# A change to a kernel

A Trainium2 kernel in Tile. Each change is traced through the code before it is run; then its result is given, and at the end why.

## The inputs

From the reference program:

~~~python
kernel_name = 'mk_gps_d4_gnn_r8_c858e6'
~~~

The reference program's inputs, by name, type and shape:

~~~text
x: float32 [1250, 512]
src: int32 [21250]
dst: int32 [21250]
edge_attr_2: float32 [21250, 2]
edge_weight: float32 [21250]
L0_gnn_Wl: float32 [3, 512, 512]
L0_gnn_bl: float32 [3, 512]
L0_gnn_Wr: float32 [3, 512, 512]
L0_gnn_br: float32 [3, 512]
L0_gnn_We: float32 [3, 2, 512]
L0_gnn_att: float32 [3, 512]
L0_gnn_b_out: float32 [3, 512]
L0_gnn_gamma: float32 [3, 512]
L0_gnn_beta: float32 [3, 512]
L0_mix_W_qkv: float32 [512, 1536]
L0_mix_W_out: float32 [512, 512]
L0_mix_b_out: float32 [512]
L0_ffn_gate_w: float32 [1, 512, 8]
L0_ffn_experts: float32 [8, 512, 512]
L1_gnn_W1: float32 [512, 1024]
L1_gnn_att_src1: float32 [4, 256]
L1_gnn_att_dst1: float32 [4, 256]
L1_gnn_b1: float32 [1024]
L1_gnn_W2: float32 [1024, 1024]
L1_gnn_att_src2: float32 [4, 256]
L1_gnn_att_dst2: float32 [4, 256]
L1_gnn_b2: float32 [1024]
L1_gnn_fcW: float32 [1024, 512]
L1_gnn_fcb: float32 [512]
L1_mix_Wq: float32 [512, 512]
L1_mix_Wk: float32 [512, 512]
L1_mix_Wv: float32 [512, 512]
L1_mix_W1: float32 [512, 512]
L1_mix_W2: float32 [512, 512]
L1_ffn_gate_w: float32 [8, 512]
L1_ffn_gate_b: float32 [8]
L1_ffn_sw1: float32 [2, 256, 512]
L1_ffn_sb1: float32 [2, 256]
L1_ffn_sw2: float32 [2, 512, 256]
L1_ffn_sb2: float32 [2, 512]
L1_ffn_rw1: float32 [8, 256, 512]
L1_ffn_rb1: float32 [8, 256]
L1_ffn_rw2: float32 [8, 512, 256]
L1_ffn_rb2: float32 [8, 512]
L2_gnn_W_bases: float32 [512, 256]
L2_gnn_W_comb: float32 [512, 32]
L2_gnn_b_comb: float32 [32]
L2_gnn_conv_bias: float32 [512]
L2_gnn_W_res: float32 [512, 512]
L2_gnn_b_res: float32 [512]
L2_gnn_gamma: float32 [512]
L2_gnn_beta: float32 [512]
L2_mix_W_qkv: float32 [1536, 512]
L2_mix_W_out: float32 [512, 512]
L2_mix_b_out: float32 [512]
L2_ffn_rc_w1: float32 [512, 512, 3]
L2_ffn_rc_b1: float32 [512]
L2_ffn_rc_w2: float32 [10, 512, 3]
L2_ffn_rc_b2: float32 [10]
L2_ffn_sh_w1: float32 [256, 512, 9]
L2_ffn_sh_b1: float32 [256]
L2_ffn_sh_w2: float32 [512, 256, 1]
L2_ffn_sh_b2: float32 [512]
L2_ffn_e_w1: float32 [10, 512, 256]
L2_ffn_e_b1: float32 [10, 256]
L2_ffn_e_w2: float32 [10, 256, 512]
L2_ffn_e_b2: float32 [10, 512]
L2_ffn_ln_g: float32 [512]
L2_ffn_ln_b: float32 [512]
L3_gnn_W: float32 [512, 512]
L3_gnn_b: float32 [512]
L3_mix_w_qkv: float32 [1536, 512]
L3_mix_w_out: float32 [512, 512]
L3_mix_b_out: float32 [512]
L3_ffn_Wg: float32 [512, 32]
L3_ffn_W1: float32 [32, 512, 512]
L3_ffn_b1: float32 [32, 512]
L3_ffn_W2: float32 [32, 512, 512]
L3_ffn_b2: float32 [32, 512]
~~~

## The kernel

This version passes the check below. Parts that the changes do not touch are left out, as marked.

~~~python
from collections import deque
from contextlib import ExitStack, contextmanager
from itertools import islice
import numpy as np
import concourse.bacc as bacc
import concourse.bass as bass
import concourse.tile as tile
from concourse import mybir
from concourse.bass_utils import run_bass_kernel_spmd
F32 = mybir.dt.float32
F32R = mybir.dt.float32r
BF16 = mybir.dt.bfloat16
F16 = mybir.dt.float16
I32 = mybir.dt.int32
U32 = mybir.dt.uint32
U16 = mybir.dt.uint16
U8 = mybir.dt.uint8
AF = mybir.ActivationFunctionType
ALU = mybir.AluOpType
AX = mybir.AxisListType
N = 1250
D = 512
NT = 10
NP = NT * 128
LAST = N - (NT - 1) * 128
E = 21250
E2 = E + N
EC = 176
ED = 168
RT = 29
# ... lines 31 to 37 stand in the diff
BR = 120
WR = (NB - 1) * BN + BR
FG = 4 * NB - 1
FT = FG * GE
BW = 4 * 27
PAIRS = ((0, 6, 0), (6, 9, 1), (9, 16, 2))
QN = 27
QK = 3
QC = 2 * QK
QP = 32
SIGNS = 20
ROOM = 15 * 128
ROOM_LAST = 11 * 128
BIG = 2.0 ** 100
SLICES = ((0, 512), (512, 512), (1024, 256))
CSL = ((0, 417), (417, 417), (834, 416))
CAP = 98
def rows(t):
    return LAST if t == NT - 1 else 128
class Net:
    def __init__(self, ctx, tc, I):
        self.tc, self.nc, self.I = tc, tc.nc, I
        nc = self.nc
        self.const = ctx.enter_context(tc.tile_pool(name="const", bufs=1))
        self.dram = ctx.enter_context(
            tc.tile_pool(name="dram", bufs=1, space=bass.MemoryType.DRAM))
        self.sm = ctx.enter_context(tc.tile_pool(name="small", bufs=2))
        self.mv = self.const.tile([128, NT, 2], F32, name="mvx")
        self.rs = self.const.tile([128, NT], F32, name="rsx")
        self.known = set()
        self._evac = 0
        c = self.const
        self.x = c.tile([128, NT, D], F32, name="x")
        self.ones = c.tile([128, 128], F32, name="ones")
        nc.vector.memset(self.ones, 1.0)
        ji = c.tile([128, 128], F32, name="iota_free")
        nc.gpsimd.iota(ji, pattern=[[1, 128]], base=0, channel_multiplier=0,
                       allow_small_or_imprecise_dtypes=True)
        self.iota = ji
        pi = c.tile([128, 1], F32, name="iota_part")
        nc.gpsimd.iota(pi, pattern=[[0, 1]], base=0, channel_multiplier=1,
                       allow_small_or_imprecise_dtypes=True)
        self.part = pi
        self.ident = c.tile([128, 128], F32, name="ident")
        nc.vector.tensor_scalar(self.ident, ji, pi, None, op0=ALU.is_equal)
        self.identb = c.tile([128, 128], BF16, name="identb")
        nc.vector.tensor_copy(self.identb, self.ident)
        self.tri = c.tile([128, 128], F32, name="tri")
# ... lines 86 to 90 left out
        self.rin = self.dram.tile([RT * 128, D], F32, name="routed_in")
        self.rout = self.dram.tile([RT * 128, D], F32, name="routed_out")
        self.dummy = c.tile([128, NT], F32, name="dummy")
        nc.vector.memset(self.dummy, 0.0)
        nc.vector.tensor_scalar(self.dummy[:, NT - 1:NT], pi, float(LAST), None, op0=ALU.is_ge)
    @contextmanager
    def psum(self, mm=4, tp=4, more=0):
        with self.tc.tile_pool(name="psum", bufs=1, space=bass.MemoryType.PSUM) as self.ps:
# ... lines 99 to 101 left out
    def weights(self, w=4, b=5):
        with self.tc.tile_pool(name="weights", bufs=w) as self.wp, \
                self.tc.tile_pool(name="biases", bufs=b) as self.bp:
# ... lines 105 to 207 left out
    def gather(self, out, table, idx):
        self.nc.gpsimd.indirect_dma_start(
            out=out, out_offset=None, in_=table,
            in_offset=bass.IndirectOffsetOnAxis(ap=idx, axis=0),
            bounds_check=table.shape[0] - 1, oob_is_err=False)
# ... lines 213 to 222 left out
    def count_edges(self):
        nc, c = self.nc, self.const
        self.given = c.tile([128, NB], F32, name="given")
        self.before = c.tile([128, NB], F32, name="before")
        with self.tc.tile_pool(name="prep0", bufs=1, side="right") as t1:
# ... lines 228 to 239 left out
            signs = t1.tile([128, ED], F32, name="signs")
            ends = t1.tile([128, 3, NB], F32, name="ends")
            for q in range(3):
                nc.vector.tensor_scalar(ends[:, q, :], self.iota[:, :NB], -float(BN),
                                        0.5 - QN * (q + 1), op0=ALU.mult, op1=ALU.add)
            ends = ends.rearrange("p q b -> p (q b)")
            for i in range(SIGNS):
                nc.scalar.activation(signs, dst, AF.Sign, bias=ends[:, i:i + 1],
                                     accum_out=cnt[:, NB + 2 + i:NB + 3 + i])
            for i in range(SIGNS, 3 * NB):
                at = float(i % NB * BN + QN * (i // NB + 1))
                nc.vector.scalar_tensor_tensor(junk, dst, at, one, op0=ALU.is_ge, op1=ALU.mult,
                                               accum_out=cnt[:, NB + 2 + i:NB + 3 + i])
            for b in range(NB + 1):
                nc.vector.scalar_tensor_tensor(junk, dst, float(b * BN), one, op0=ALU.is_ge,
# ... lines 255 to 288 left out
    def prepare_edges(self):
# ... lines 290 to 293 left out
        self.srcI = c.tile([128, ng * GE], I32, name="srcI")
# ... lines 295 to 297 left out
        with self.tc.tile_pool(name="prep", bufs=1, side="right") as t1:
            start = t1.tile([128, NB], F32, name="start")
            if self.fast:
                nc.vector.tensor_scalar(start, self.iota[:, :NB], 4.0, None, op0=ALU.mult)
# ... lines 302 to 306 left out
    def place_edges(self, t1, start):
# ... lines 308 to 316 left out
        for i, x in enumerate((self.iota[:ng, :NB], start[:ng], self.given[:ng],
# ... lines 318 to 333 left out
        nc.gpsimd.iota(idx, pattern=[[1, n5]], base=0, channel_multiplier=0,
                       allow_small_or_imprecise_dtypes=True)
# ... lines 336 to 340 left out
        nc.vector.tensor_scalar(nodes, node, -1.0, float(N), op0=ALU.mult, op1=ALU.add)
# ... lines 342 to 351 left out
    def place_loops(self, t1, idx, node, nodes, place):
# ... lines 353 to 360 left out
        nc.vector.tensor_scalar(late, i, float(QP), None, op0=ALU.is_ge)
        for q in (2, 3):
            nc.vector.scalar_tensor_tensor(late, i, float(QP * q), late, op0=ALU.is_ge,
# ... lines 364 to 374 left out
    def place_groups(self, t1, start):
# ... lines 376 to 385 left out
        nc.vector.tensor_scalar(nt[:, NB - 1:], nt[:, NB - 1:], float(N - NB * BN), None,
# ... lines 387 to 394 left out
        nc.gpsimd.iota(ti, pattern=[[1, NG]], base=0, channel_multiplier=0,
                       allow_small_or_imprecise_dtypes=True)
        pm = t1.tile([128, 1], F32, name="pm")
        nc.vector.tensor_scalar(pm, self.part, float(BN), None, op0=ALU.is_ge)
# ... lines 399 to 409 left out
        for b in range(NB):
# ... lines 411 to 416 left out
            if b:
                nc.vector.scalar_tensor_tensor(block, ti, start[:, b:b + 1], block,
                                               op0=ALU.is_ge, op1=ALU.add)
# ... lines 420 to 426 left out
    def take_edges(self, t1, edgeI, node, m1, at):
# ... lines 428 to 450 left out
        self.local = self.dram.tile([NB, 4 * n5], BF16, name="local")
# ... lines 452 to 455 left out
    def sort_edges(self, t1, start):
        nc = self.nc
        tab = self.dram.tile([128 * T, 6], F32, name="edge_table")
        with self.tc.tile_pool(name="sort", bufs=1) as p:
# ... lines 460 to 480 left out
            for b in range(1, NB + 1):
                nc.vector.tensor_scalar(ge[:, b, :], dst, float(b * BN), None, op0=ALU.is_ge)
# ... lines 483 to 495 left out
            base = p.tile([128, NB], F32, name="base")
            nc.vector.tensor_scalar(base, start, 128.0 * GE, -1.0, op0=ALU.mult, op1=ALU.add)
            nc.vector.tensor_tensor(base, base, before, op=ALU.add)
# ... lines 499 to 501 left out
            for b in range(NB):
                nc.vector.scalar_tensor_tensor(tmp, inc[:, b, :], base[:, b:b + 1], eq[:, b, :],
# ... lines 504 to 521 left out
    def onehot_steps(self):
        nc = self.nc
        self.nbt = self.dram.tile([self.ng, BW if self.fast else 128, 128 * GE],
                                  U8 if self.fast else BF16, name="nbt")
        self.oht = self.dram.tile([self.ng, 128, 128 * GE], BF16, name="oht")
        self.stab = self.dram.tile([NP, 12], F32, name="stab")
        if self.fast:
            self.hbt = self.dram.tile([NB, 128, QC * 128], BF16, name="hbt")
            self.nbl = self.dram.tile([NB, BW, 128], U8, name="nbl")
        with self.tc.tile_pool(name="oh", bufs=2) as p, \
                self.tc.tile_pool(name="oh1", bufs=1) as p1:
# ... lines 533 to 543 left out
            for g in range(self.groups):
                ohb = p.tile([128, GE, 128], BF16, tag="ohb", name="ohb")
                nc.vector.tensor_tensor(
                    ohb, self.iota.unsqueeze(1).to_broadcast([128, GE, 128]),
# ... lines 548 to 550 left out
                if self.fast:
# ... lines 552 to 561 left out
                    if last:
                        new = p.tile([128, 12], F32, tag="acc", name="acc", bufs=3)
                        nc.vector.tensor_copy(new, m4)
                        self.store_block(nc.sync, self.stab, b, new)
# ... lines 566 to 585 left out
    def mark_rows(self, p, p1):
# ... lines 587 to 590 left out
        nc.vector.tensor_scalar(off, self.part, float(QP), None, op0=ALU.is_ge)
        for q in (2, 3):
            nc.vector.scalar_tensor_tensor(off, self.part, float(QP * q), off, op0=ALU.is_ge,
# ... lines 594 to 598 left out
        nc.vector.tensor_scalar(off, off, float(QN), -1000.0, op0=ALU.is_ge, op1=ALU.mult)
        nc.vector.tensor_tensor(row, row, off, op=ALU.add)
        two = p1.tile([128, 3], F32, name="two")
        nc.vector.tensor_scalar(two[:, 2:], self.part, 2.0 * QN, -2.0 * QN, op0=ALU.is_ge,
# ... lines 603 to 614 left out
        for b in range(NB):
            src = at.pop(b)
# ... lines 617 to 639 left out
    def mean_edges(self):
        nc = self.nc
        self.eat = self.dram.tile([10, self.ng * GE * 128], F32, name="eat")
        mtab = self.dram.tile([RUN + NP + RUN, 2], F32, name="mtab")
        with self.tc.tile_pool(name="mean", bufs=1) as p1:
# ... lines 645 to 669 left out
                at = 128 * GE - n
                parts = [(QP * q, QP * q + QP, QN * q) for q in range(4)] if self.fast else \
                    ((0, n, 0),)
                for lo, hi, m in parts:
                    one = p1.tile([self.ng, n], F32, tag="mgl", name="mgl")[:, :hi - lo]
                    nc.vector.tensor_tensor(one, mg[:, m:m + hi - lo, i], self.loops[:, lo:hi],
                                            op=ALU.mult)
                    nc.vector.tensor_tensor(f[:, at + lo:at + hi], f[:, at + lo:at + hi], one,
                                            op=ALU.add)
                hi = p1.tile([self.ng, 128 * GE], F32R, name="hi%d" % i)
                nc.scalar.copy(hi, f)
                lo = p1.tile([self.ng, 128 * GE], F32R, name="lo%d" % i)
                nc.vector.tensor_tensor(lo, f, hi.bitcast(F32), op=ALU.subtract)
                for j, x in enumerate((hi, hi, lo, lo)):
                    nc.sync.dma_start(self.eat[4 * i + j].rearrange("(g e) -> g e", g=self.ng),
                                      x.bitcast(F32))
            one = p1.tile([self.ng, 128 * GE], F32, name="one")
            nc.vector.memset(one, 1.0)
            for i in (8, 9):
                nc.sync.dma_start(self.eat[i].rearrange("(g e) -> g e", g=self.ng), one)
            self.turn_fields((2, 3))
    def count_steps(self):
        nc = self.nc
        p = self.count_pool
        wide = p.tile([128, NP], F16, tag="wide", name="wide", bufs=1)
        nc.gpsimd.iota(wide, pattern=[[1, NP]], base=0, channel_multiplier=0,
                       allow_small_or_imprecise_dtypes=True)
        acc = p.tile([128, NP], F32, tag="acc", name="acc", bufs=2)
        nc.vector.memset(acc, 0.0)
        for g in range(NG):
            ohb = p.tile([128, GE, 128], BF16, tag="ohb", name="ohb", bufs=3)
            nc.sync.dma_start(ohb.rearrange("p j e -> p (j e)"), self.oht[g])
            sums = []
            for i, (s, n) in enumerate(SLICES):
                sums.append((self.tp([128, n]) if i < 2 else self.mm([128, n]), s, n))
            for j in range(GE):
                ohs = p.tile([128, NP], BF16, tag="ohs", name="ohs", bufs=2)
                nc.vector.tensor_scalar(ohs, wide, self.rec[:, g * GE + j, 0:1], None,
                                        op0=ALU.is_equal)
                for m, s, n in sums:
                    nc.tensor.matmul(m, lhsT=ohb[:, j, :], rhs=ohs[:, s:s + n],
                                     start=j == 0, stop=j == GE - 1)
            new = p.tile([128, NP], F32, tag="acc", name="acc", bufs=2)
            for m, s, n in sums:
                nc.vector.scalar_tensor_tensor(new[:, s:s + n], acc[:, s:s + n],
                                               self.same[:, g:g + 1], m,
                                               op0=ALU.mult, op1=ALU.add)
# ... lines 717 to 722 stand in the diff
        wide = p.tile([128, N + 1], F16, tag="wide", name="wide")
        nc.gpsimd.iota(wide, pattern=[[1, N + 1]], base=-1, channel_multiplier=0,
                       allow_small_or_imprecise_dtypes=True)
        at = p.tile([128, self.ng * GE], F32, tag="at", name="at")
        nc.vector.tensor_scalar(at, self.rec[:, :, 0], -1.0, 0.5, op0=ALU.mult, op1=ALU.add)
# ... lines 728 to 739 stand in the diff
                nc.vector.tensor_scalar(o, wide, self.rec[:, t, 0:1], 2.0, op0=ALU.is_ge,
                                        op1=ALU.mult)
            elif signs:
                nc.scalar.activation(o, wide, AF.Sign, bias=at[:, t:t + 1])
            else:
                nc.vector.tensor_scalar(o, wide, self.rec[:, t, 0:1], None, op0=ALU.is_equal)
            made[i] = o
        for i in range(2):
            make(i)
        for i, (b, g, j) in enumerate(tiles):
            if i + 2 < len(tiles):
                make(i + 2)
            first = i == 0 or tiles[i - 1][0] != b
            last = i + 1 == len(tiles) or tiles[i + 1][0] != b
            if first:
                sums = [(self.more([128, n]), s, n) for s, n in slices]
            o = made.pop(i)
            for m, s, n in sums:
                nc.tensor.matmul(m, lhsT=hot[g][:, j, :], rhs=o[:, s:s + n], start=first,
                                 stop=last)
            if last:
                new = p.tile([128, NP], F16, tag="acc", name="acc")
                nc.vector.memset(new[:, N:], 0.0)
                if signs:
                    half = p.tile([128, N + 1], F32, tag="half", name="half")
                    for m, s, n in sums:
                        nc.scalar.activation(half[:, s:s + n], m, AF.Copy, scale=0.5)
                    nc.vector.tensor_tensor(new[:, :N], half[:, 1:], half[:, :N],
                                            op=ALU.subtract)
                else:
                    for m, s, n in sums:
                        c = s == 0
                        nc.scalar.copy(new[:, s - 1 + c:s - 1 + n], m[:, int(c):])
                self.store_block(nc.sync, self.ctab, b, new)
            yield
    def count(self, n=1):
        for _ in range(n):
            next(self.counting, None)
    def linear_attention_steps(self, xn, xT, w_qkv, w_out, b_out, qscale, finish, added=None,
                               need=None, ws=None):
        nc = self.nc
        HT = NT // 2
        def phi(out, psum):
            r = tmp.tile([128, D], F32, tag="r", name="r")
            nc.scalar.activation(r, psum, AF.Relu, scale=-1.0)
            nc.scalar.activation(r, r, AF.Exp, scale=-1.0)
            nc.vector.scalar_tensor_tensor(out, psum, 0.0, r, op0=ALU.max, op1=ALU.add)
        with self.tc.tile_pool(name="la", bufs=1) as p, \
                self.tc.tile_pool(name="latmp", bufs=2) as tmp:
# ... lines 789 to 840 left out
            for i in range(NT + 2):
# ... lines 842 to 858 left out
                if 1 <= i <= NT:
                    qT = tmp.tile([128, 4, 128], F32, tag="qT", name="qT")
                    self.transpose_tile(qT, Q.pop(i - 1))
                    QT[i - 1] = qT
                yield
                if i >= 2:
                    t = i - 2
                    self.add_to_x(t, self.nat(QT.pop(t), kvo, 0))
# ... lines 867 to 869 left out
    def gatv2(self, cur):
        nc, I = self.nc, self.I
        W = D + 1
        with self.tc.tile_pool(name="gat", bufs=3) as p, \
                self.tc.tile_pool(name="gatw", bufs=2) as pw:
            state = {}
            def prepare(k):
                L = {}
                L["tl"] = self.dram.tile([NP, W], F32, name="xl%d" % k)
                L["tr"] = self.dram.tile([WR + 8, 2, D], F32, name="xr%d" % k)
                L["H"] = self.dram.tile([NP, W], F32, name="h%d" % k)
# ... lines 881 to 933 left out
            def edges(L):
# ... lines 935 to 940 left out
                def load(g):
                    xl = p.tile([128, GE, W], F32, tag="xl", name="xl", bufs=6)
                    for j in range(GE):
                        t = g * GE + j
                        self.gather(xl[:, j, :], L["tl"][:, :], self.srcI[:, t:t + 1])
# ... lines 946 to 974 left out
                def logits(i):
                    g, j = divmod(i, GE)
                    d = G[g]
                    s = M.pop(i)
# ... lines 979 to 1025 left out
                def combine(g):
                    d = G.pop(g)
# ... lines 1028 to 1101 left out
    def store_block(self, engine, table, b, src):
        R = min(BN, NP - b * BN)
        for lo, hi in ((0, 96), (96, R)):
            engine.dma_start(table[b * BN + lo:b * BN + hi], src[lo:hi])
    def gat_vectors(self, k, pool):
        nc, I = self.nc, self.I
        L = {"k": k, "pool": pool}
        L["tl"] = self.dram.tile([NP, D + 1], F32, name="xl%d" % k)
        L["tr"] = self.dram.tile([NP + 16, 2, D], F32, name="xr%d" % k)
        L["ends"] = self.dram.tile([10, D], F32, name="xe%d" % k)
        L["vb"] = self.dram.tile([2, D], F32, name="vb%d" % k)
# ... lines 1113 to 1115 left out
    def gat_weights(self, L, p):
# ... lines 1117 to 1139 left out
        nc.vector.tensor_scalar(sign[:4], self.part[:4], 3.0, None, op0=ALU.is_ge)
# ... lines 1141 to 1215 left out
    def gatv2_fast(self, L, xtab):
        nc, I = self.nc, self.I
        with self.tc.tile_pool(name="gat", bufs=2) as p, self.weights(2, 1):
# ... lines 1219 to 1222 left out
            for k in range(3):
                otab = self.dram.tile([NP, D], F32, name="x%d" % (k + 1))
# ... lines 1225 to 1227 left out
    def gat_layer(self, L, p, xtab, otab, big):
# ... lines 1229 to 1252 left out
        def load(g):
# ... lines 1254 to 1256 left out
            for j in range(GE - plain):
                t = g * GE + j
                self.gather(xl[:, j, :], L["tl"][:, :], self.srcI[:, t:t + 1])
# ... lines 1260 to 1331 left out
        def logits(i):
            g, j = divmod(i, GE)
            d = G[g]
            s = M.pop(i)
# ... lines 1336 to 1342 left out
        def tiles(b):
# ... lines 1344 to 1411 left out
        def mix(b, k):
            def rows_of(t):
                return G[4 * b + t // GE]["xl"][:, t % GE, :D]
            def f():
# ... lines 1416 to 1418 left out
                n = tiles(b)
# ... lines 1420 to 1435 left out
        def finish(b):
            d = B.pop(b)
# ... lines 1438 to 1443 left out
            nc.vector.scalar_tensor_tensor(h, d["y"], r, cur.pop(b),
# ... lines 1445 to 1532 left out
        late.extend((1, f) for f in L.pop("rest", ()))
# ... lines 1534 to 1598 left out
    def run(self, fast):
# ... lines 1600 to 1602 left out
        with self.tc.tile_pool(name="arm", bufs=1) as self.arm:
# ... lines 1604 to 1622 left out
    def layer0_ffn_to_layer1_attn(self):
        fast = self.fast
        count_ctx = ExitStack()
        def count_pool():
            self.count_pool = count_ctx.enter_context(
                self.tc.tile_pool(name="count", bufs=1, side="right"))
        self.ctab = self.dram.tile([NP, NP], F16 if fast else F32, name="ctab")
        with self.tc.tile_pool(name="l1a", bufs=1) as p:
            xnT = p.tile([128, 4, NP], F32, name="xnT")
            with self.tc.tile_pool(name="l1b", bufs=1) as pb:
                xn = pb.tile([128, NT, D], F32, name="xn")
                with self.weights(), self.psum(3, 2, 3) if fast else self.psum():
                    count_pool()
                    self.counting = self.count_blocks(range(CB), True) if fast else iter(())
                    ws = self.layer0_ffn(xn, xnT)
                    self.count(NB * 16)
                    count_ctx.close()
                    count_pool()
                    if fast:
                        steps = islice(self.count_blocks(range(CB, NB), False), 3, None, 4)
# ... lines 1643 to 1648 left out
            with self.psum(2, 2, 4), self.tc.tile_pool(name="l1g", bufs=1, side="right") as pg:
                self.gat_dense(xnT, pg)
    def layer0_attn(self):
        nc, I = self.nc, self.I
        with self.tc.tile_pool(name="l0", bufs=1) as p:
            xn = p.tile([128, NT, D], F32, name="xn")
            with self.tc.tile_pool(name="edge", bufs=1, side="right") as pe:
# ... lines 1656 to 1658 left out
                with self.tc.tile_pool(name="l0t", bufs=1) as pt:
                    xnT = pt.tile([128, 4, NP], F32, name="xnT")
                    self.turn_fields(range(6))
                    nc.vector.tensor_copy(self.srcI, self.rec[:, :, 0])
# ... lines 1663 to 1665 left out
                        lambda o, d: nc.vector.tensor_scalar(o, d, 1e-6, None, op0=ALU.add))
                    for _ in self.onehot_steps():
                        next(steps, None)
                    self.mean_edges()
                    for _ in steps:
                        pass
            self.gatv2(xn)
    def layer0_attn_fast(self):
        nc, I = self.nc, self.I
        xtab = self.dram.tile([NP, D], F32, name="x0")
        with self.tc.tile_pool(name="gat0", bufs=1) as pv:
            self.gat_first(pv, xtab)
    def gat_first(self, pv, xtab):
        nc, I = self.nc, self.I
        L = self.gat_vectors(0, pv)
        with self.tc.tile_pool(name="l0", bufs=1) as p, \
                self.tc.tile_pool(name="l0tab", bufs=2) as pt:
            xn = p.tile([128, NT, D], F32, name="xn")
            xnT = p.tile([128, 4, NP], F32, name="xnT")
            with self.tc.tile_pool(name="edge", bufs=1, side="right") as pe, \
                    self.weights(), self.psum(4, 3, 1):
                self.edge_pool = pe
                for _ in self.gat_weights(L, pt):
                    pass
                self.prepare_edges()
                for t in range(NT):
                    self.ready(t)
                for t in range(NT):
                    self.norm_tile(t, xn[:, t, :])
                    nc.scalar.dma_start(xtab[t * 128:(t + 1) * 128, :], xn[:, t, :])
                    self.transpose_tile(xnT[:, :, t * 128:(t + 1) * 128], xn[:, t, :])
                self.turn_fields(range(6))
                nc.vector.tensor_copy(self.srcI, self.rec[:, :, 0])
                attention = self.linear_attention_steps(
                    xn, xnT, I["L0_mix_W_qkv"], I["L0_mix_W_out"], I["L0_mix_b_out"], 1.0,
                    lambda o, d: nc.vector.tensor_scalar(o, d, 1e-6, None, op0=ALU.add))
                next(attention)
                def steps():
                    for t in range(NT):
                        for i, f in enumerate(self.gat_tables(
                                L, pt, t, lambda c: xnT[:, c, t * 128:(t + 1) * 128],
                                self.mm)):
                            f()
                            if i % 5 == 4:
                                yield
                    yield from attention
                steps = steps()
                for i, _ in enumerate(self.onehot_steps()):
# ... lines 1714 to 1719 stand in the diff
        with self.psum(4, 2, 1):
            self.gatv2_fast(L, xtab)
    def load_x(self, src):
        nc = self.nc
        nc.vector.memset(self.x[:, NT - 1, :], 0.0)
        main = (NT - 1) * 128
        nc.sync.dma_start(self.x[:, :NT - 1, :],
                          src[:main, :].rearrange("(t p) d -> p t d", p=128))
        nc.sync.dma_start(self.x[:LAST, NT - 1, :], src[main:, :])
    def layer0_ffn(self, xn, xnT):
        nc, I = self.nc, self.I
        M = N // 8
        RM = NP // 8
        buf = self.buf
        obuf = self.dram.tile([8 * RM, D], F32, name="l0moe_out")
        with self.tc.tile_pool(name="l0f", bufs=1) as p, \
                self.tc.tile_pool(name="l0ft", bufs=2, side="right") as tmp:
            g1 = ExitStack()
            pg = g1.enter_context(self.tc.tile_pool(name="l0g", bufs=1))
            for t in range(NT):
                self.norm_tile(t, xn[:, t, :])
                self.transpose_tile(xnT[:, :, t * 128:(t + 1) * 128], xn[:, t, :])
                self.count(1)
            gw = pg.tile([128, 4, 8], F32, name="gw")
            nc.sync.dma_start(gw, I["L0_ffn_gate_w"][0].rearrange("(k p) n -> p k n", p=128))
            K = pg.tile([128, NT, 8], F32, name="K")
            nc.vector.memset(K[:, NT - 1, :], 0.0)
            for t in range(NT):
                r = rows(t)
                g = self.nat(xnT, gw, t, n=8)
                nc.vector.tensor_scalar(K[:r, t, :], g[:r], 1e-10, None, op0=ALU.max)
            for it in range(8):
                tot = self.tp([128, NT * 8])
                nc.tensor.matmul(tot, lhsT=self.ones, rhs=K.rearrange("p t e -> p (t e)"),
                                 start=True, stop=True)
                cs = tmp.tile([128, 8], F32, tag="cs", name="cs")
                nc.vector.tensor_reduce(cs, tot.rearrange("p (t e) -> p e t", e=8), AX.X, ALU.add)
                nc.vector.reciprocal(cs, cs)
                nc.vector.tensor_tensor(K, K, cs.unsqueeze(1).to_broadcast([128, NT, 8]),
                                        op=ALU.mult)
                rs = tmp.tile([128, NT], F32, tag="rsum", name="rsum")
                nc.vector.tensor_reduce(rs, K, AX.X, ALU.add)
                nc.vector.tensor_tensor(rs, rs, self.dummy, op=ALU.add)
# ... lines 1763 to 1769 stand in the diff
                nc.tensor.transpose(q, K[:, t, :], self.ident)
                nc.vector.tensor_copy(KT[:, t * 128:(t + 1) * 128], q)
            work = [KT[:, :N]]
            for i in range(2):
                w = pg.tile([8, N], F32, name="work%d" % i)
                work.append(w)
            cur = 0
            for i in range(0, M, 8):
                m8 = tmp.tile([8, 8], F32, tag="m8", name="m8")
                nc.vector.max(m8, work[cur])
                if M - i < 8:
                    nc.vector.memset(m8[:, M - i:], -1.0)
                nxt = 1 if cur != 1 else 2
# ... lines 1783 to 1789 stand in the diff
            nc.vector.scalar_tensor_tensor(sel[:, 0, :N], KT[:, :N], 0.5, sel[:, 1, :N],
                                           op0=ALU.is_gt, op1=ALU.mult)
            nc.vector.memset(KT, 1.0)
            base = pg.tile([8, 1], F32, name="base")
            nc.vector.tensor_scalar(base, self.part[:8], float(RM), None, op0=ALU.mult)
            inc = pg.tile([8, NP], F32, name="inc")
            nc.vector.tensor_tensor_scan(inc, KT, sel[:, 0, :], 0.0, op0=ALU.mult, op1=ALU.add)
            self.count(8)
            slots = pg.tile([40, NP], F32, name="slots")
            nc.gpsimd.memset(slots, 0.0)
            nc.vector.scalar_tensor_tensor(slots[:8], inc, base, sel[:, 0, :],
                                           op0=ALU.add, op1=ALU.mult)
            nc.vector.tensor_copy(slots[32:40], sel[:, 1, :])
            q = self.tp([128, NT, 40])
            for t in range(NT):
                nc.tensor.transpose(q[:, t, :], slots[:, t * 128:(t + 1) * 128],
                                    self.ident[:40, :40])
            cnt = p.tile([128, NT], F32, name="cnt")
            nc.vector.tensor_reduce(cnt, q[:, :, 32:40], AX.X, ALU.add)
            nc.vector.tensor_scalar(cnt, cnt, 1.0, None, op0=ALU.add)
            nc.vector.reciprocal(cnt, cnt)
            place = p.tile([128, NT, 2], F32, name="place")
            nc.vector.tensor_reduce(place[:, :, 0], q[:, :, 0:8], AX.X, ALU.max)
            nc.vector.tensor_reduce(place[:, :, 1], q[:, :, 0:8], AX.X, ALU.add)
            nc.vector.tensor_tensor(place[:, :, 1], place[:, :, 1], place[:, :, 0],
                                    op=ALU.subtract)
            none = p.tile([128, NT, 2], F32, name="none")
            nc.vector.tensor_scalar(none, place, 0.0, None, op0=ALU.is_equal)
            G = p.tile([128, NT, 2], F32, name="G")
            nc.vector.tensor_scalar(G, none, -1.0, 1.0, op0=ALU.mult, op1=ALU.add)
            nc.vector.tensor_tensor(G, G, cnt.unsqueeze(2).to_broadcast([128, NT, 2]),
                                    op=ALU.mult)
            nc.vector.tensor_scalar(place, place, -1.0, None, op0=ALU.add)
            nc.vector.scalar_tensor_tensor(place, none, 65536.0, place, op0=ALU.mult,
                                           op1=ALU.add)
            putI = p.tile([128, NT, 2], I32, name="putI")
            nc.vector.tensor_copy(putI, place)
            nc.vector.tensor_scalar(place, place, float(8 * RM - 1), None, op0=ALU.min)
            getI = p.tile([128, NT, 2], I32, name="getI")
            nc.vector.tensor_copy(getI, place)
            for t in range(NT):
                for j in range(2):
                    self.scatter(buf, putI[:, t, j:j + 1], xn[:, t, :], "l0moe")
            self.count_even = True
            self.count(56)
            g1.close()
            g1 = ExitStack()
# ... lines 1837 to 1858 left out
            with self.tc.manual_schedule(engines={mybir.EngineType.Pool}):
                for t in range(NT):
                    for j in range(2):
                        g = tmp.tile([128, D], F32, tag="g", name="g", bufs=6)
                        self.gather(g, obuf[:, :], getI[:, t, j:j + 1])
# ... lines 1864 to 1867 left out
                    self.count(1)
# ... lines 1869 to 1871 left out
    def clear(self, p):
        nc = self.nc
        self.buf = self.dram.tile([NP, D], F32, name="l0moe_in")
# ... lines 1875 to 1878 left out
        for t in range(RT):
            nc.sync.dma_start(self.rin[t * 128:(t + 1) * 128, :], zero)
            if t >= (2 * N + 8 * 127) // 128:
                nc.sync.dma_start(self.rout[t * 128:(t + 1) * 128, :], zero)
    def clear_places(self, p):
        nc = self.nc
        self.rin3 = self.dram.tile([32 * CAP, D + 2], F32, name="routed_in3")
        self.gtab = self.dram.tile([NP + 128, 4], F32, name="gates3")
# ... lines 1887 to 1890 left out
        nc.gpsimd.iota(zero[:, D:D + 1].bitcast(I32), pattern=[[0, 1]], base=NP,
                       channel_multiplier=1)
# ... lines 1893 to 1898 left out
    def global_attention(self, xn, xnT, ws, steps):
        nc, I = self.nc, self.I
        with self.tc.tile_pool(name="ga", bufs=3) as big, \
                self.tc.tile_pool(name="ga1", bufs=1) as p1, \
                self.tc.tile_pool(name="gatmp", bufs=2) as tmp:
# ... lines 1904 to 1910 left out
            for f in range(4):
# ... lines 1912 to 1914 left out
                nc.vector.tensor_reduce(mx[:, f:f + 1], kT[:, f, :N], AX.X, ALU.max)
                nc.vector.tensor_scalar(mx[:, f:f + 1], mx[:, f:f + 1], -1.0, None, op0=ALU.mult)
                nc.scalar.activation(kT[:, f, :N], kT[:, f, :N], AF.Exp, bias=mx[:, f:f + 1],
# ... lines 1918 to 1974 left out
    def load_counts(self, p, C, ntab, t):
        nc = self.nc
        dt = self.ctab.dtype
        if t == 0:
            self.ctabT = self.dram.tile([NT, 128, NP], U16, name="ctabT")
# ... lines 1980 to 1995 left out
    def gat_dense(self, xnT, pg):
# ... lines 1997 to 2001 left out
        ntab = self.dram.tile([NP, NP], BF16, name="ntab")
# ... lines 2003 to 2014 left out
        def fetch(q):
            layer, h, k, nm = names(q)
            cols = slice(h * 256, (h + 1) * 256)
            w = pg.tile([128, 8, 258], F32, tag="w", name="w", bufs=2)
            nc.sync.dma_start(w[:, :k, :256],
                              I[nm[0]][:, cols].rearrange("(k p) n -> p k n", p=128))
            att = pg.tile([128, 2, 256], F32, tag="att", name="att", bufs=1)
            for i in range(2):
                nc.sync.dma_start(att[:, i, :], I[nm[1 + i]][h].unsqueeze(0)
                                  .to_broadcast([128, 256]))
            bias = pg.tile([128, 258], F32, tag="bias", name="bias", bufs=2)
            nc.gpsimd.memset(bias[:, 256:], 0.0)
            nc.sync.dma_start(bias[:, :256], I[nm[3]][cols].unsqueeze(0)
                              .to_broadcast([128, 256]))
            ws[q] = w, att, bias
        def products(q):
            layer, h, k, nm = names(q)
            w, att, bias = ws.pop(q)
# ... lines 2033 to 2040 left out
            if q < 7:
                fetch(q + 1)
# ... lines 2043 to 2061 left out
        def largest(q):
# ... lines 2063 to 2070 left out
            for t in range(NT):
                neg = p.tile([128, NP], BF16, tag="neg", name="neg", bufs=2)
                nc.sync.dma_start(neg, ntab[t * 128:(t + 1) * 128, :])
                junk = p.tile([128, N], BF16, tag="junk", name="junk", bufs=1)
                nc.vector.tensor_tensor_reduce(out=junk, in0=ar[:, :N], in1=neg[:, :N],
# ... lines 2076 to 2144 left out
        def layer(first, beside):
# ... lines 2146 to 2151 left out
            for i, (q, k, s) in enumerate(steps):
# ... lines 2153 to 2166 left out
                e = E.pop((q, k, s))
# ... lines 2168 to 2182 left out
        fetch(0)
# ... lines 2184 to 2188 left out
        with self.tc.tile_pool(name="lc", bufs=2) as pc:
# ... lines 2190 to 2195 left out
        with self.tc.tile_pool(name="gd", bufs=1) as p:
# ... lines 2197 to 2223 left out
    def top2(self, p, v):
# ... lines 2225 to 2233 left out
        for j in range(2):
            o = p.tile([128, n], F32, tag="oh%d" % j, name="oh")
            nc.vector.tensor_scalar(o, self.iota[:, :n], f8[:, j:j + 1], None, op0=ALU.is_equal)
# ... lines 2237 to 2253 left out
    def top2_all(self, p, v):
# ... lines 2255 to 2257 left out
        nc.vector.tensor_scalar(back, self.iota[:, :n], -1.0, float(n), op0=ALU.mult,
# ... lines 2259 to 2280 left out
    def route(self, p, ohs, rows_in, keep):
# ... lines 2282 to 2304 left out
        tiles = p.tile([128, n], F32, name="tiles")
        nc.vector.tensor_copy(tiles, ni)
        end = p.tile([128, n], F32, name="end")
        nc.vector.tensor_tensor_scan(end, self.ones[:, :n], tiles, 0.0, op0=ALU.mult,
                                     op1=ALU.add)
        start = p.tile([128, n], F32, name="start")
        nc.vector.tensor_tensor(start, end, tiles, op=ALU.subtract)
        base = p.tile([128, n], F32, name="base")
        nc.vector.tensor_scalar(base, start, 128.0, None, op0=ALU.mult)
        place = p.tile([128, NT, n], F32, name="place")
        nc.vector.tensor_tensor(place, pre[:, :NT, :], rank, op=ALU.add)
        nc.vector.tensor_tensor(place, place, base.unsqueeze(1).to_broadcast([128, NT, n]),
# ... lines 2317 to 2334 left out
        for e in range(1, n):
            nc.vector.scalar_tensor_tensor(expert, self.iota[:1, :RT], start[:1, e:e + 1],
                                           expert, op0=ALU.is_ge, op1=ALU.add)
# ... lines 2338 to 2341 left out
    def experts(self, table, n, rowI, act, bufs=4, beside=None):
        nc = self.nc
        ntiles = (2 * N + n * 127) // 128
        with self.tc.tile_pool(name="ex", bufs=2) as p, \
# ... lines 2346 to 2359 left out
            for i in range(ntiles):
                xe, w = xes.pop(0), ws.pop(0)
# ... lines 2362 to 2400 left out
        steps = tail[:-1] + [arrive, turn]
# ... lines 2402 to 2411 left out
    def layer1_ffn(self):
        nc, I = self.nc, self.I
        keep = self.begin_tail("l1t")
        with self.tc.tile_pool(name="l1f", bufs=1) as p, \
                self.tc.tile_pool(name="l1ft", bufs=2) as tmp:
# ... lines 2417 to 2486 left out
        def fetch(t):
            for j in range(2):
                gs[t, j] = keep.tile([128, D], F32, tag="g", name="g", bufs=6)
                self.gather(gs[t, j], self.rout[:, :], getI[:, t, j:j + 1])
        def add(t):
            for j in range(2):
                self.add_scaled(t, gs.pop((t, j)), gates[:, t, j:j + 1])
            self.ready(t)
        self.tail = [fetch, add]
    def both_added(self):
        count = [0] * NT
        def added(t):
            count[t] += 1
            if count[t] == 2:
                self.ready(t)
        return added
    def layer2_attn(self):
# ... lines 2504 to 2506 left out
        with self.tc.tile_pool(name="l2", bufs=1) as p:
# ... lines 2508 to 2520 left out
            with self.tc.tile_pool(name="egc", bufs=2) as tmp, \
                    self.tc.tile_pool(name="egc1", bufs=1) as p1:
# ... lines 2523 to 2612 left out
    def begin_convs(self):
# ... lines 2614 to 2631 left out
        def ahead(n=3):
            while order and len(G) < n:
                piece(*order.pop(0))
        self.ahead, self.piece_tile = ahead, piece_tile
        ahead(1)
    def layer2_ffn(self):
# ... lines 2638 to 2640 left out
        with self.tc.tile_pool(name="l2f", bufs=1) as p:
# ... lines 2642 to 2645 left out
            nc.vector.memset(lgT[:, N:], 0.0)
            with ExitStack() as es:
# ... lines 2648 to 2652 left out
                def conv(src, f, off, taps, put, bank):
                    gs = [G.pop((src.tensor.name, f, j)) for j in range(taps // 3)]
# ... lines 2655 to 2687 left out
                with self.tc.tile_pool(name="l2x", bufs=1) as px:
# ... lines 2689 to 2710 left out
                rc = cp1.tile([128, 4, N + 2], F32, name="rc")
                nc.vector.memset(rc[:, :, 0:1], 0.0)
                nc.vector.memset(rc[:, :, N + 1:], 0.0)
                for f in range(4):
                    def gelu(y, m0, n, i):
                        o = rc[:, f, 1:1 + N].rearrange("p (m two) -> p two m", two=2)
# ... lines 2717 to 2774 left out
                nc.vector.memset(sh[:, :, N:], 0.0)
                last = []
                def shared():
                    for f in range(2):
                        def silu(y, m0, n, i):
                            o = sh[:, f, :N].rearrange("p (m two) -> p two m", two=2)
# ... lines 2781 to 2805 left out
                def beside(i):
                    for _ in range(14 if i < 0 else 0 if 5 <= i < 8 else 2):
                        if next(steps, self) is self and left and i >= 23:
                            second(left.pop(0))
# ... lines 2810 to 2824 left out
        pg = self.tails.enter_context(self.tc.tile_pool(name="l2g", bufs=6, side="right"))
        gs = {}
        def fetch(t):
            for j in range(2):
                gs[t, j] = pg.tile([128, D], F32, tag="g", name="g")
                self.gather(gs[t, j], self.rout[:, :], getI[:, t, j:j + 1])
        def add_rows(t):
            for j in range(2):
                nc.vector.scalar_tensor_tensor(z[:, t, :], gs.pop((t, j)), ev[:, t, j:j + 1],
# ... lines 2834 to 2845 left out
        self.tail = [fetch, add_rows, scale, add]
    def gcn_scales(self):
# ... lines 2848 to 2857 left out
        if self.fast:
            dtab = self.dram.tile([NB * BN], F32, name="dinv")
# ... lines 2860 to 2866 left out
    def layer3_attn(self):
        nc, I = self.nc, self.I
        added = self.both_added()
        with self.tc.tile_pool(name="l3", bufs=1) as p:
# ... lines 2871 to 2877 left out
            th = self.dram.tile([NP, D], F32, name="gcn_h")
            H = self.dram.tile([NP, D], F32, name="gcn_sum")
            dinv = self.dinv
            w = self.weight(I["L3_gnn_W"], 4, D)
            keep = self.tails.enter_context(
                self.tc.tile_pool(name="gcn0", bufs=2, side="right"))
# ... lines 2884 to 2889 left out
            with self.tc.tile_pool(name="gcn", bufs=2) as tmp:
# ... lines 2891 to 2901 left out
                def fetch(t):
                    hs = tmp.tile([128, D], F32, tag="hs", name="hs", bufs=8)
                    self.gather(hs, th[:, :], self.srcI[:, t:t + 1])
                    W[t] = hs
                def split(t):
                    hs = W.pop(t)
# ... lines 2908 to 2913 left out
                    nc.vector.tensor_scalar(oh, self.iota, self.rec[:, t, 1:2], None,
# ... lines 2915 to 2925 left out
                tiles = list(range(NT))
                T = self.groups * GE
                for t in range(6):
                    fetch(t)
                split(0)
                for g in range(self.groups):
# ... lines 2932 to 2938 left out
                    for j in range(GE):
                        t = g * GE + j
                        if t + 6 < T:
                            fetch(t + 6)
                        if t + 1 < T:
                            split(t + 1)
                        oh, hl = HL.pop(t)
# ... lines 2946 to 2949 left out
                    if self.fast and last:
# ... lines 2951 to 2955 left out
                        self.store_block(nc.scalar, H, b, new)
                    if self.fast and k == 2 and tiles and (tiles[0] + 1) * 128 <= g // 4 * BN:
                        add(tiles.pop(0))
# ... lines 2959 to 2964 left out
                for i, _ in enumerate(steps):
                    if tiles and i:
                        add(tiles.pop(0))
                for t in tiles:
                    add(t)
    def layer3_ffn(self):
        nc, I = self.nc, self.I
        NE, ROWS = 32, 32 * CAP
        with self.tc.tile_pool(name="l3f", bufs=1) as p, \
                self.tc.tile_pool(name="l3w", bufs=7) as pw, \
                self.tc.tile_pool(name="l3ft", bufs=2) as tmp:
# ... lines 2976 to 2986 left out
            nc.gpsimd.iota(xn[:, :, D].bitcast(I32), pattern=[[128, NT]], base=0,
                           channel_multiplier=1)
# ... lines 2989 to 3020 left out
            with self.tc.tile_pool(name="l3r", bufs=1) as pr1:
# ... lines 3022 to 3039 left out
                nc.vector.scalar_tensor_tensor(
                    pre, self.iota[:, :NE].unsqueeze(1).to_broadcast([128, NT, NE]), float(CAP),
# ... lines 3042 to 3058 left out
                nc.vector.tensor_tensor(
                    prod, ohs[0], self.iota[:, :NE].unsqueeze(1).to_broadcast([128, NT, NE]),
# ... lines 3061 to 3097 left out
            def fetch(e):
                gates[e] = tmp.tile([CAP, 4], F32, tag="g", name="g", bufs=8)
                self.gather(gates[e], self.gtab[:, :], tok[:, e:e + 1])
            for e in range(5):
                fetch(e)
            for e in range(NE):
# ... lines 3104 to 3107 left out
                if e + 5 < NE:
                    fetch(e + 5)
                g = gates.pop(e)
# ... lines 3111 to 3140 left out
def layout(inputs):
# ... lines 3142 to 3144 left out
    src[:E], dst[:E] = a.pop("src"), a.pop("dst")
    src[E:E2] = dst[E:E2] = np.arange(N)
    edata = np.zeros((n, 4), np.float32)
    edata[:E, 0:2] = a.pop("edge_attr_2")
    edata[:E, 2] = 1.0
    edata[:E, 3] = a.pop("edge_weight")
# ... lines 3151 to 3160 left out
    for name in ("L1_mix_Wq", "L1_mix_Wk", "L1_mix_Wv", "L1_mix_W2",
                 "L1_ffn_gate_w", "L1_ffn_sw1", "L1_ffn_sw2", "L1_ffn_rw1", "L1_ffn_rw2",
                 "L2_mix_W_qkv", "L2_mix_W_out", "L3_mix_w_qkv", "L3_mix_w_out"):
        a[name + "T"] = np.swapaxes(a.pop(name), -1, -2)
# ... lines 3165 to 3170 left out
    a["L1_ffn_table"] = table(a.pop("L1_ffn_rw1T"), a.pop("L1_ffn_rb1"), a.pop("L1_ffn_rw2T"))
    a["L2_ffn_table"] = table(a.pop("L2_ffn_e_w1"), a.pop("L2_ffn_e_b1"), a.pop("L2_ffn_e_w2"))
    a["L2_ffn_rc_w1p"] = (a.pop("L2_ffn_rc_w1").reshape(4, 128, 4, 128, 3)
                          .transpose(0, 3, 4, 2, 1).reshape(4, 128, 12, 128))
    a["L2_ffn_rc_w2p"] = (a.pop("L2_ffn_rc_w2").reshape(10, 4, 128, 3)
                          .transpose(2, 3, 1, 0).reshape(128, 12, 10))
    a["L2_ffn_sh_w1p"] = (a.pop("L2_ffn_sh_w1").reshape(2, 128, 4, 128, 9)
                          .transpose(0, 3, 4, 2, 1).reshape(2, 128, 36, 128))
    a["L2_ffn_sh_w2T"] = a.pop("L2_ffn_sh_w2")[:, :, 0].T
    w3 = np.stack([a.pop("L3_ffn_W1"), a.pop("L3_ffn_W2")], 1)
    a["L3_ffn_Wp"] = (w3.reshape(64, 4, 128, D).transpose(0, 2, 1, 3).reshape(64, 128, 4 * D))
    a["L3_ffn_b1p"] = a.pop("L3_ffn_b1").reshape(32, 4, 128).transpose(2, 0, 1)
    return {k: np.ascontiguousarray(v) for k, v in a.items()}
def kernel(**inputs):
# ... lines 3185 to 3200 left out
    return r.results[0]["out"][:N]
~~~

## The check

Each version is built for the chip and then run in the instruction-level simulator with its race detector on. The run must end, and the outputs must be finite and agree with the reference within bounds. A version can fail by a data race, a semaphore race, a deadlock, NaN or inf, wrong values, a read of memory that it has not written, or a refusal by the build. The simulator fills memory that was never written with NaN and refuses most reads of bytes that still belong to an earlier tile. Tile gives a tile its slot at its first write; tiles of one tag take their slots in the order in which the code first writes them, while other ready work may be reordered; a deadlock over slots is found when the kernel is built. The race detector takes semaphore waits and drains, with what follows from them, as order. Queue order serves between TensorE's matmuls and transposes, except in the row-tile case below; on another engine it does not order a compute instruction's write after an earlier compute instruction's read, whatever the distance. It also counts as data races, when nothing orders them, two engines on one PSUM bank and 32-partition quadrant, reads included; two matmuls from different row tiles of one tiling mode into one bank and quadrant; and two Pool instructions in which different Q7 cores both read or both write the same 16 partitions, the cores being counted from each operand's start partition. A wait on an engine's compute instruction covers its earlier compute instructions. Most reads of SBUF or PSUM bytes last written under another tensor's name are refused, padding included.

## Change 1, to the kernel above

~~~diff
--- before.py
+++ after.py
@@ -31,7 +31,7 @@
 RUN = 512
 BN = 107
 NB = 12
-CB = 8
+CB = 12
 GE = 4
 NG = 55
 T = NG * GE
@@ -717,6 +717,20 @@
             self.scatter(self.ctab, self.lastI[:, g:g + 1], new, "ctab")
             acc = new
             yield
+    def step_rows(self, p, t):
+        nc = self.nc
+        if t == 0:
+            self.steps = self.dram.tile([NP, N + 1], BF16, name="steps")
+            self.step_wide = p.tile([128, N + 1], F16, tag="stepw", name="stepw", bufs=1)
+            nc.gpsimd.iota(self.step_wide, pattern=[[1, N + 1]], base=-1, channel_multiplier=0,
+                           allow_small_or_imprecise_dtypes=True)
+            self.step_row = p.tile([128, NT], F32, tag="stepr", name="stepr", bufs=1)
+            nc.gpsimd.iota(self.step_row, pattern=[[128, NT]], base=0, channel_multiplier=1,
+                           allow_small_or_imprecise_dtypes=True)
+        o = p.tile([128, N + 1], BF16, tag="steps", name="steps")
+        nc.vector.tensor_scalar(o, self.step_wide, self.step_row[:, t:t + 1], 2.0, op0=ALU.is_ge,
+                                op1=ALU.mult)
+        nc.sync.dma_start(self.steps[t * 128:(t + 1) * 128, :], o)
     def count_blocks(self, blocks, signs):
         nc, p = self.nc, self.count_pool
         self.count_even = False
@@ -728,12 +742,27 @@
         slices = [(0, 512), (512, 512), (1024, N + 1 - 1024)]
         tiles = [(b, g, j) for b in blocks for g in range(4 * b, min(4 * b + 4, FG))
                  for j in range(GE)]
-        made, hot = {}, {}
+        if not tiles:
+            return
+        made, hot, fetched = {}, {}, {}
+        def fetch(i):
+            b, g, j = tiles[i]
+            o = p.tile([128, N + 1], BF16, tag="ohg", name="ohg", bufs=3)
+            t = g * GE + j
+            self.gather(o, self.steps[:, :], self.srcI[:, t:t + 1])
+            fetched[i] = o
         def make(i):
             b, g, j = tiles[i]
             if j == 0:
                 hot[g] = p.tile([128, GE, 128], BF16, tag="ohb", name="ohb", bufs=3)
                 nc.sync.dma_start(hot[g].rearrange("p j e -> p (j e)"), self.oht[g])
+            if signs and not self.count_even:
+                for k in range(i + 1, min(i + 5, len(tiles))):
+                    if tiles[k][2] % 2 and k not in fetched:
+                        fetch(k)
+            if i in fetched:
+                made[i] = fetched.pop(i)
+                return
             o = p.tile([128, N + 1], BF16, tag="ohs", name="ohs", bufs=3 + signs)
             t = g * GE + j
             if signs and self.count_even and j % 2:
@@ -1714,6 +1743,8 @@
                     next(steps, None)
                     if i == 20:
                         self.clear(pt)
+                    if 22 <= i < 42 and i % 2 == 0:
+                        self.step_rows(pt, (i - 22) // 2)
                 self.mean_edges()
                 for _ in steps:
                     pass
@@ -1763,7 +1794,7 @@
                 nc.vector.reciprocal(rs, rs)
                 nc.vector.tensor_tensor(K, K, rs.unsqueeze(2).to_broadcast([128, NT, 8]),
                                         op=ALU.mult)
-                self.count(1)
+                self.count(2)
             KT = pg.tile([8, NP], F32, name="KT")
             for t in range(NT):
                 q = self.tp([8, 128])
@@ -1783,7 +1814,7 @@
                 nc.vector.match_replace(out=work[nxt], in_to_replace=m8, in_values=work[cur],
                                         imm_value=-1.0)
                 cur = nxt
-                self.count(2)
+                self.count(4)
             sel = pg.tile([8, 2, NP], F32, name="sel")
             nc.vector.memset(sel[:, :, N:], 0.0)
             nc.vector.tensor_tensor(sel[:, 1, :N], work[cur], KT[:, :N], op=ALU.not_equal)
~~~

### Trace

1. The hunks, in order.
- `CB` goes from 8 to 12: `count_blocks(range(CB), True)` covers all 12 blocks, and `count_blocks(range(CB, NB), False)` gets an empty range.
- New `step_rows`: DRAM tile `steps` [1280, 1251] bf16; in pool `pt` the tags `stepw` (F16, 1 slot), `stepr` (F32, 1 slot), `steps` (bf16, 2 slots); two iotas, one `tensor_scalar` and one store per call.
- `count_blocks`: an early return on empty `tiles`; new `fetch`, a gather from `steps` by `srcI` into tag `ohg` (`bufs=3`, pool `count`); `make` fetches ahead and takes fetched tiles.
- `gat_first`: `step_rows(pt, (i - 22) // 2)` at even i from 22 to 40.
- `layer0_ffn`: `count(1)` becomes `count(2)` in the 8-trip loop, `count(2)` becomes `count(4)` in the top-k loop.

2. The table. i = 22, 24, ..., 40 gives t = 0..9 and rows 0..1279, the whole of `steps`. This needs at least 41 yields from `onehot_steps`. The printed loop is `for g in range(self.groups)`, with FG = 47; its yield lines are left out. `step_row[p, t]` = 128t + p and `step_wide[c]` = c - 1, from -1 to 1249, exact in F16. Row r holds 2 where c - 1 >= r and 0 elsewhere. The direct form is `tensor_scalar(o, wide, self.rec[:, t, 0:1], 2.0, op0=ALU.is_ge, op1=ALU.mult)` with the same `wide`, and `srcI` is `tensor_copy(self.srcI, self.rec[:, :, 0])`. Row `srcI[p, t]` of the table therefore equals the direct result. `srcI` lives in `c`, and the bounds check is 1279 against node numbers below 1250; how empty edge places are filled is left out.

3. Mixing 2/0 rows with Sign rows. `at` = 0.5 - src, so Sign gives +1 where c - 1 >= src and -1 below. The 2/0 row is that plus a constant 1 along c. After `scale=0.5`, `half[:, 1:] - half[:, :N]` cancels any constant along c, and both forms leave 1 at column src. A gathered tile in place of a Sign tile gives the same counts.

4. Legality. Both iotas and the gather are GpSimd work on SBUF and DRAM, with no PSUM operand. The gather is bf16 into bf16, rows of 2502 bytes. The `tensor_scalar` has one tensor input and a pointer scalar, both from partition 0. Every byte of `o` is written before its store, and `steps` is written under its own name before `layer0_ffn` reads it.

5. Step counts. `tiles` has 11 x 16 + 12 = 188 entries, since block 11 has only g = 44..46 (FT = 188 agrees). M = 156 gives 20 top-k trips. Before `self.count_even = True` the calls sum to 10 + 16 + 80 + 8 = 114 steps, iterations 0..113, so `make` has reached index 115. The remaining 74 are covered by `count(56)` and at the latest by `count(NB * 16)`. In the second call `tiles` is empty: `wide` and `at` are written, the generator returns, and `islice` yields nothing. All of `ctab`'s blocks come from the first call.

6. The `ohg` tiles by hand. List index parity equals j parity because GE = 4. The look-ahead is `for k in range(i + 1, min(i + 5, len(tiles)))`, guarded by `k not in fetched`.
- `make(0)`: k = 1..4, fetches 1 and 3 (tiles A, B).
- `make(1)`: k = 2..5, fetches 5 (tile C), then pops 1 into `made`.
- Three `ohg` tiles are now written and none has been read. All 3 slots are held.
- Iteration 0 calls `make(2)`: k = 3..6, both 3 and 5 are in `fetched`, no fetch. The matmuls of tile 0 follow.
- Iteration 1 calls `make(3)`: k = 4..7, fetches 7 (tile D), the fourth tile. It is traced before the matmuls that read A, which come later in the same iteration.
A popped index is never fetched again, because k starts above i.

7. Does D waiting for A's slot close a cycle? D's gather needs A released, which needs the three matmuls of tile 1. Those need A's gather, `hot[0]`, the `sums` banks and the matmuls of tile 0. None of them reads D or anything written after D under the `ohg` tag. Tiles of one tag are first written in code order, A, B, C, D, while other ready work may be reordered. The matmuls of tile 1 can therefore be scheduled before D's gather, and the wait resolves.

8. A middle trip. Iteration 57 calls `make(59)`, which fetches 63 while 57, 59 and 61 hold the slots. The matmuls of tile 57 free a slot and depend only on earlier tiles. In general the fetch of tile k waits on the readers of tile k - 6, whose inputs are `ohg` k - 6, `ohs` tiles up to k - 7 and `ohb`. `ohs` has 4 slots and, until `count_even` is True, takes only even indices. `ohb` has 3 slots with at most 2 live. At a block edge the new `more` banks wait for the `half` copies of the previous block, which depend only on earlier work: its matmuls and the earlier uses of the one-slot `half` and `acc` tiles. The chain always points backward.

9. The GpSimd queue. At run time, a gather holding for a slot blocks what is queued behind it. Other GpSimd work traced behind the first gather, up to the scatters, is `nc.gpsimd.memset(slots, 0.0)` and the 20 scatters into `buf`, which feed no count matmul. The last fetch is in `make(115)`, for index 119. The block under `manual_schedule(engines={mybir.EngineType.Pool})` comes after `count_even` is True, so no `ohg` gather is traced there.

10. The switch. After it, 117 and 119 are still in `fetched` and are popped by `make(117)` and `make(119)`. From 121 on, odd tiles take the VectorE branch. No fetched tile is left without a reader, and every `ohg` slot is released.

11. Ordering. The stores into `steps` and the gathers out of it are DMAs on different queues. The Trainium skill, "DMA: Bandwidth & Descriptors", states that only the completion semaphore orders a DMA after the one that wrote its source. The gather names `self.steps[:, :]` whole, so Tile records its dependency on all ten stores. Each slot reuse of `ohg` follows a release that depends on the TensorE readers. The new iotas write all 128 partitions from partition 0, each core its own 16.

12. Space. Pool `count` grows by 3 x 2502 = 7506 bytes per partition, plus padding, beside `xn`, `xnT`, the weights and the `l0f` pools. Pool `pt` grows by 2502 + 40 + 2 x 2502 = 7546 bytes beside the edge, attention and `oh` pools. Some of the other tile sizes are left out, so neither total can be formed.

13. Weighing. No fault follows from the printed lines. The riskiest new access is the fourth `ohg` gather, traced while three slots are held; it is closed by the matmul line `rhs=o[:, s:s + n]` for tile k - 6, which depends on nothing later. The open risks, in order, are a refusal for SBUF space, a slot deadlock at build if the scheduler cannot place the readers first, and padded indices in unseen lines. The forecast is a pass.

Verdict before the run: it passes the check (chance of passing: 62 in 100).

### Result

The version passed the check.

## Why change 1 passed

A near version produced NaN or inf:

~~~text
NonfiniteError: steps_1155 has 17514 nan elements, 10.9375% of the runs that the gather moves
~~~

From that version to this one:

~~~diff
--- before.py
+++ after.py
@@ -32,5 +32,5 @@
 BN = 107
 NB = 12
-CB = 8
+CB = 12
 GE = 4
 NG = 55
@@ -731,5 +731,5 @@
         nc.vector.tensor_scalar(o, self.step_wide, self.step_row[:, t:t + 1], 2.0, op0=ALU.is_ge,
                                 op1=ALU.mult)
-        self.store_block(nc.sync, self.steps, t, o)
+        nc.sync.dma_start(self.steps[t * 128:(t + 1) * 128, :], o)
     def count_blocks(self, blocks, signs):
         nc, p = self.nc, self.count_pool
@@ -743,4 +743,6 @@
         tiles = [(b, g, j) for b in blocks for g in range(4 * b, min(4 * b + 4, FG))
                  for j in range(GE)]
+        if not tiles:
+            return
         made, hot, fetched = {}, {}, {}
         def fetch(i):
@@ -1793,5 +1795,5 @@
                 nc.vector.tensor_tensor(K, K, rs.unsqueeze(2).to_broadcast([128, NT, 8]),
                                         op=ALU.mult)
-                self.count(1)
+                self.count(2)
             KT = pg.tile([8, NP], F32, name="KT")
             for t in range(NT):
@@ -1813,5 +1815,5 @@
                                         imm_value=-1.0)
                 cur = nxt
-                self.count(2)
+                self.count(4)
             sel = pg.tile([8, 2, NP], F32, name="sel")
             nc.vector.memset(sel[:, :, N:], 0.0)
~~~

The riskiest place was the coverage of the DRAM table `steps`. The rule comes from the code: the gather takes row `srcI[p, t]`, so every row a source node can name must be written, and row r must hold the step for node r.

`step_row[p, t]` is 128t + p. The line `nc.sync.dma_start(self.steps[t * 128:(t + 1) * 128, :], o)` puts partition p at row 128t + p, and t = 0..9 fills rows 0..1279.

The near version stored with `self.store_block(nc.sync, self.steps, t, o)`, which is built for blocks of `BN` = 107 rows and writes `table[b * BN + lo:b * BN + hi]`. Ten calls fill rows 0..1069 only. Rows 1070..1279 keep the simulator's NaN fill, and nodes 1070..1249 are valid sources. The message fits: 17514 = 14 x 1251 and 10.9375% = 14/128, so 14 of the 128 gathered rows were never written, and the only unwritten rows are those with an index of 1070 or more. The message names the table `steps`, which only the gather in `fetch` reads, but not which tile's gather it was.

For t >= 1 that store also put the step of node 128t + p in row 107t + p, which would give wrong counts (not run). `store_block` is correct for `ctab`, whose blocks are 107 rows. The pass settles nothing about the chip.

The trace in hindsight. Step 2 decided it: i = 22..40 gives t = 0..9 and rows 0..1279, each row r equal to the direct result for node r. Steps 6 to 8 closed the `ohg` slot wait correctly.

The result settles the open doubts for the build and the simulator: SBUF space sufficed, no slot deadlock was found, `onehot_steps` yielded often enough to write the rows that were gathered, and no padded index brought in NaN.

Three steps rested on left-out lines: step 2 (the yields of `onehot_steps`, the filling of empty edge places), step 9 (the engine of `scatter`, other GpSimd work) and step 12 (the pool totals).

To carry over. When a change adds a DRAM table that a gather reads by index, list the rows the stores cover and check that row r holds the value computed for index r. A store helper may carry a different block height (107 here) from the 128-row tiles being stored.
